# A change to a kernel

A Trainium2 kernel in raw Bass. Each change is traced through the code before it is run; then its result is given, and at the end why.

## The inputs

From the reference program:

~~~python
kernel_name = 'mk_flamingo_gated_d1_seqx_r2_12b81b'
~~~

The reference program's inputs, by name, type and shape:

~~~text
x: float32 [16, 512, 512]
ctx_2048: float32 [16, 512, 1024]
itok_Bx1_68_817: int32 [16, 1]
g_xattn: float32 [1]
g_ffn: float32 [1]
L0_xattn_b: float32 [512]
L0_ffn_w1: float32 [8, 512, 256]
L0_ffn_b1: float32 [8, 256]
L0_ffn_w2: float32 [8, 256, 512]
L0_ffn_b2: float32 [8, 512]
L0_ffn_centroids: float32 [8, 512]
L0_ffn_w_route: float32 [8, 512]
~~~

## The kernel

This version passes the check below. Parts that the changes do not touch are left out, as marked.

~~~python
from contextlib import ExitStack
import concourse.bass as bass
from concourse import mybir
F32 = mybir.dt.float32
F32R = mybir.dt.float32r
I32 = mybir.dt.int32
ALU = mybir.AluOpType
ACT = mybir.ActivationFunctionType
AX = mybir.AxisListType
P = 128
HG = 4
STEPS_IN_BODY = 8
LN_EPS = 1e-5
NORM_EPS = 1e-12
MASK = -1e12
ROUND = float(3 << 22)
RSQRT_BITS = float(0x5F3759DF)
FAR = float(1 << 20)
class Step:
    def __init__(self, rnd, l, groups):
        self.rnd, self.l, self.groups = rnd, l, groups
    def on(self, off):
        return self.rnd is not None or 0 <= self.l + off < self.groups
    def count(self, per, off, k):
        v = per * (self.l + off) + k
        return v if self.rnd is None else self.rnd * (per * STEPS_IN_BODY) + v
    def batch(self, per, off, k):
        v = per * ((self.l + off) // 4) + k
        return v if self.rnd is None else self.rnd * (per * STEPS_IN_BODY // 4) + v
    def pair(self, per, off, k):
        v = per * ((self.l + off) // 2) + k
        return v if self.rnd is None else self.rnd * (per * STEPS_IN_BODY // 2) + v
    def bpair(self, per, off, k):
        v = per * ((self.l + off) // 8) + k
# ... lines 35 to 56 stand in the diff
        for name, off in TURNS:
            if 0 <= n + off < groups:
                table[(n, name)] = k
                k += 1
    return table
def flamingo_kernel(nc, x, ctx_in, lens, g_xattn, g_ffn, b_in, w1, b1, w2, b2, cent, w_route, out):
    B, S, D = x.shape
    E, _, DE = w1.shape
    H = 16
    DH = D // H
    NG = H // HG
    NT = S // P
    G = B * NG
    TOK = B * S
    KD = D // P
    KE = DE // P
    CAP = TOK
    BLK = 512
    LIST = E * CAP
    assert NG == 4 and NT == 4 and S == 512 and D == 512 and B % 2 == 0 and E == 8 and DH == 32
    W3 = 3 * DH
    LN2 = RSQRT_STEPS + 6
    LN1 = RSQRT_STEPS + 10
    turns = turn_table(G)
    per_round = len(TURNS) * STEPS_IN_BODY
    x_d = x.rearrange("b (i p) d -> b p i d", p=P)
    c_d = ctx_in.rearrange("b (i p) d -> b p i d", p=P)
    out_d = out.rearrange("b (i p) d -> b p i d", p=P)
    out_rows = out.rearrange("b s d -> (b s) d")
    xn_d = nc.dram_tensor("xn_rows", (TOK, D), F32).ap()
    bm_d = nc.dram_tensor("bias_mask_rows", (B, 2, S), F32).ap()
    list_d = nc.dram_tensor("expert_lists", (LIST + BLK, 2), I32).ap()
    tab_d = nc.dram_tensor("block_table", (P, 2), I32).ap()
    outer = ExitStack()
    with outer:
        def keep(name, shape, dt=F32):
            return outer.enter_context(nc.sbuf_tensor(name, shape, dt))
        def sem(name):
            return outer.enter_context(nc.semaphore(name))
        ident = keep("ident", [P, P])
        ones = keep("ones", [P, P])
        lower = keep("lower", [P, P])
        msum = keep("msum", [P, E])
        tab = keep("tab", [1, 2 * P + 5], I32)
        hold = keep("hold", [P, 9])
        N_ROUNDS = 2 * P + 4
        with ExitStack() as ctx:
            def sb(name, shape, dt=F32):
                return ctx.enter_context(nc.sbuf_tensor(name, shape, dt))
            def ps(name, shape):
                return ctx.enter_context(nc.psum_tensor(name, shape, F32))
            stA = sb("stA", [P, 4, HG, S], F32R)
            stB = sb("stB", [P, 4, HG, S], F32R)
            rowQ = sb("rowQ", [P, 2, NT, HG, W3], F32R)
            rowK = sb("rowK", [P, 2, NT, HG, W3], F32R)
            xin = sb("xin", [P, 2, NT, D])
            kin = sb("kin", [P, 2, NT, D])
            vin = sb("vin", [P, 2, NT, D])
            xres = sb("xres", [P, 2, NT, D])
# ... lines 116 to 122 stand in the diff
            mv = sb("mv", [P, NT, 2])
            mean = sb("mean", [P, 2, NT])
            varx = sb("varx", [P, NT])
            varx2 = sb("varx2", [P, NT])
            rstd = sb("rstd", [P, 2, NT])
            mx = sb("mx", [P, NT, HG])
            nm = sb("nm", [P, NT, 2, HG], F32R)
            mT = sb("mT", [2 * HG, S], F32R)
            tanh_a = sb("tanh_a", [P, 1])
            tanh_f = sb("tanh_f", [P, 1])
# ... lines 133 to 135 left out
            mvb = sb("mvb", [P, 2])
            rsb = sb("rsb", [P, 2])
            rst = sb("rst", [P, 2])
            varb = sb("varb", [P, 2])
            nrm = sb("nrm", [P, 2])
            lg = sb("lg", [P, 2 * E])
            logit = sb("logit", [P, E])
            top8 = sb("top8", [P, 8])
            mask = sb("mask", [P, 2, E])
            shifted = sb("shifted", [P, 2, E])
            expo = sb("expo", [P, 2, E])
            chosen = sb("chosen", [P, E])
            gsum = sb("gsum", [P, 2])
            e_off = sb("e_off", [P, E])
            token = sb("token", [P, 1])
            slot_f = sb("slot_f", [P, E])
            slot = sb("slot", [P, 2, E], I32)
            entry = sb("entry", [P, 2, E, 2], I32)
# ... lines 154 to 156 left out
            psS, psM, psT, psO, psD = banks[0:2], banks[2:4], banks[4:6], banks[6], banks[7]
            with (nc.sbuf_tensor("len_i", [P, B], I32) as len_i,
# ... lines 159 to 174 left out
                s_dve = sem("setup_dve")
# ... lines 176 to 178 left out
                with nc.Block() as block:
# ... lines 180 to 211 left out
                    def _(dve):
# ... lines 213 to 216 left out
                        dve.tensor_copy(len_f[:, :], len_i[:, :]).then_inc(s_dve, 1)
                        dve.tensor_copy(len_cf[:, 0:1], len_c[:, 0:1]).then_inc(s_dve, 1)
                        dve.tensor_copy(kpos_f, kpos[:, :]).then_inc(s_dve, 1)
                        dve.wait_ge(s_dve, 3)
                        dve.tensor_scalar(live[:, :], len_f[:, :], 1.0, None, ALU.is_ge).then_inc(s_dve, 1)
                        dve.tensor_scalar(len_cf[:, 1:2], len_cf[:, 0:1], 1.0, None, ALU.is_ge).then_inc(s_dve, 1)
                        dve.tensor_scalar(b_all, kpos_f, len_cf[:, 0:1], MASK, ALU.is_ge, ALU.mult).then_inc(s_dve, 1)
                        dve.tensor_tensor_reduce(cen2, cen, cen, 1.0, 0.0, ALU.mult, ALU.add,
                                                 cn[:, 0:1]).then_inc(s_dve, 1)
                        dve.wait_ge(s_dve, 7)
                        dve.tensor_tensor(kpos_f, b_all, b_row, ALU.add).then_inc(s_dve, 1)
                        dve.tensor_scalar(cn[:, 1:2], cn[:, 0:1], NORM_EPS * NORM_EPS, None, ALU.max).then_inc(s_dve, 1)
                        dve.wait_ge(s_dve, 9)
                        dve.tensor_scalar(b_all, kpos_f, len_cf[:, 1:2], None, ALU.mult).then_inc(s_dve, 1)
                        dve.wait_ge(s_dve, 10)
                        dve.tensor_copy(b_split[:, 0, :], b_all).then_inc(s_dve, 1)
                        dve.wait_ge(s_dve, 11)
                        dve.tensor_tensor(b_split[:, 1, :], b_all, b_split[:, 0, :].bitcast(F32),
# ... lines 235 to 241 stand in the diff
                    @block.scalar
                    def _(act):
                        act.wait_ge(s_load, 16 * 7)
                        act.activation(tanh_a[:, :], gates_in[:, 0:1], ACT.Tanh).then_inc(s_act, 1)
                        act.activation(tanh_f[:, :], gates_in[:, 1:2], ACT.Tanh).then_inc(s_act, 1)
                    @block.tensor
                    def _(pe):
                        pe.wait_ge(s_load, 16 * 7)
                        pe.wait_ge(s_pool, 10)
                        pe.wait_ge(s_dve, 15 + RSQRT_STEPS)
                        for k in range(KD):
                            pe.transpose(psT[0][:, 2 * E * k:2 * E * k + E], cen2[:, k * P:(k + 1) * P], ident[0:E, 0:E])
                            last = pe.transpose(psT[0][:, 2 * E * k + E:2 * E * k + 2 * E], wro[:, k * P:(k + 1) * P],
                                                ident[0:E, 0:E])
                        last.then_inc(s_pe, 1)
            s_x = [sem(f"x_loaded{i}") for i in range(2)]
            s_k = [sem(f"k_loaded{i}") for i in range(2)]
            s_v = [sem(f"v_loaded{i}") for i in range(2)]
            s_res = [sem(f"residual_loaded{i}") for i in range(2)]
            s_bm = [sem(f"bias_rows_loaded{i}") for i in range(4)]
            s_md = [sem(f"max_rows_placed{i}") for i in range(2)]
            s_x1 = [sem(f"x1_stored{i}") for i in range(2)]
            s_xns = [sem(f"xn2_stored{i}") for i in range(2)]
            s_list = [sem(f"entries_stored{i}") for i in range(2)]
# ... lines 266 to 272 stand in the diff
            s_stat = sem("ln1_stats")
            s_xg = sem("q_normalised")
            s_hi = sem("hi_parts")
            s_lo = sem("lo_parts")
            s_ln2 = sem("ln2_steps")
            s_route = sem("route_steps")
            s_gexp = sem("gate_exp")
            s_msum = sem("counts_added")
            s_disp = sem("dispatch_steps")
            s_turn = [sem(f"turned{i}") for i in range(2)]
            s_took = [sem(f"turn_taken{i}") for i in range(2)]
            def turn_of(st, name, off=0):
                if st.rnd is None:
                    k = turns[(st.l + off, name)]
                    return k % 2, k // 2
                k = turns[(STEPS_IN_BODY + st.l + off, name)]
                return k % 2, st.rnd * (per_round // 2) + (k // 2 - per_round // 2)
            def put_turn(eng, st, name):
                i, before = turn_of(st, name)
                eng.wait_ge(s_took[i], before)
                return psT[i], s_turn[i]
            def take_turn(eng, st, name):
                i, before = turn_of(st, name)
                eng.wait_ge(s_turn[i], before + 1)
                return psT[i], s_took[i]
# ... lines 298 to 307 left out
            def _(sp):
                def step(st):
                    if st.g() == 0:
                        par = (st.l // 4) % 2
                        if st.on(8):
# ... lines 313 to 315 left out
                            sp.dma_start(xin[:, par, :, :], x_d[bass.ds(b, 1)].rearrange("a p i d -> p (a i) d")).then_inc(s_x[par], 16)
                            sp.dma_start(kin[:, par, :, :], c_d[bass.ds(b, 1), :, :, 0:D].rearrange("a p i d -> p (a i) d")).then_inc(s_k[par], 16)
                        if st.on(0):
                            if st.rnd is not None or st.l >= 8:
                                sp.wait_ge(s_x1[par], st.bpair(16, 0, 0))
                                sp.wait_ge(s_ln2, st.count(LN2, -4, 0))
                            b = st.batch(1, 0, 0)
                            sp.dma_start(xres[:, par, :, :], x_d[bass.ds(b, 1)].rearrange("a p i d -> p (a i) d")).then_inc(s_res[par], 16)
                    if st.g() == 1 and st.on(4):
                        par = (st.l // 4 + 1) % 2
                        if st.rnd is not None or st.l >= 4:
                            sp.wait_ge(s_pv, st.batch(16, 0, 0))
                        b = st.batch(1, 4, 0)
                        sp.dma_start(vin[:, par, :, :], c_d[bass.ds(b, 1), :, :, D:2 * D].rearrange("a p i d -> p (a i) d")).then_inc(s_v[par], 16)
                    if st.on(3):
                        g = st.g(3)
                        if st.rnd is not None or st.l >= 1:
                            sp.wait_ge(s_qk, st.count(16, 0, 0))
                        b = st.batch(1, 3, 0)
                        for j in range(HG):
                            sp.dma_start(stA[96:98, g, j, :].bitcast(F32), bm_d[bass.ds(b, 1)].rearrange("a t s -> (a t) s")).then_inc(s_bm[g], 16)
                    if st.on(1):
                        i, before = turn_of(st, "MT")
                        sp.wait_ge(s_took[i], before + 1)
                        for t in range(2):
# ... lines 341 to 348 stand in the diff
                        sp.wait_ge(s_ln2, st.count(LN2, -4, LN2))
                        t = st.count(1, -4, 0)
                        sp.dma_start(xn_d.rearrange("(t p) d -> t p d", p=P)[bass.ds(t, 1)].rearrange("a p d -> (a p) d"),
                                     xn2[:, st.l % 2, :]).then_inc(s_xns[st.l % 2], 16)
                all_steps(sp, step)
                for i in range(2):
                    sp.wait_ge(s_x1[i], 16 * (B // 2))
                    sp.wait_ge(s_xns[i], 16 * (G // 2))
            @block.gpsimd
            def _(pool):
                def step(st):
                    if st.on(4):
                        r = st.l % 2
                        q3 = rowQ[:, r, :, :, :].rearrange("p i h c -> p (i h) c")
                        k3 = rowK[:, r, :, :, :].rearrange("p i h c -> p (i h) c")
                        pool.wait_ge(s_xg, st.count(4, 4, 4))
                        pool.wait_ge(s_hi, st.count(2, 4, 1))
                        pool.tensor_tensor(q3[:, :, 2 * DH:W3], xg[:, r, :, :].rearrange("p i (h c) -> p (i h) c", c=DH),
                                           q3[:, :, 0:DH].bitcast(F32), ALU.subtract).then_inc(s_lo, 1)
                        kpar = ((st.l + 4) // 4) % 2
                        ksrc = kin[:, kpar, :, st.g() * P:(st.g() + 1) * P]
                        pool.wait_ge(s_hi, st.count(2, 4, 2))
                        pool.tensor_tensor(rowK[:, r, :, :, DH:2 * DH], ksrc.rearrange("p i (h c) -> p i h c", c=DH),
                                           rowK[:, r, :, :, 0:DH].bitcast(F32), ALU.subtract).then_inc(s_lo, 1)
                    if st.on(-6):
                        r = st.l % 2
                        pool.wait_ge(s_disp, st.count(7, -6, 7))
                        if st.rnd is not None:
                            pool.tensor_tensor(hold[:, 3 + r:4 + r], ones[:, 0:1], ones[:, 0:1], ALU.add)
                        for e in range(E):
                            pool.indirect_dma_start(list_d, bass.IndirectOffsetOnAxis(ap=slot[:, r, e:e + 1], axis=0),
                                                    entry[:, r, e, :], None, bounds_check=LIST - 1,
                                                    oob_is_err=False).then_inc(s_list[r], 16)
                all_steps(pool, step)
                for i in range(2):
                    pool.wait_ge(s_list[i], 16 * E * (G // 2))
            @block.scalar
            def _(act):
                def evac_stack(st, k):
                    side, j, g = k % 2, k // 2, st.g(3)
                    if k == 0:
                        if st.rnd is not None or st.l >= 1:
                            act.wait_ge(s_qk, st.count(16, 0, 0))
                    bank, took = take_turn(act, st, f"T{k}")
                    dst = (stB, stA)[side]
                    act.activation(dst[0:W3, g, j, :], bank[0:W3, :], ACT.Copy).then_inc(took, 1)
                def step(st):
                    for s in range(16):
                        u, j = s // 4, s % 4
                        if st.on(0):
                            if j == 0 and (u >= 2 or st.rnd is not None or st.l >= 1):
                                act.wait_ge(s_pv, st.count(4, 0, u - 1))
                            act.wait_ge(s_qk, st.count(16, 0, s + 1))
                            act.activation(prob[:, u % 2, j, :], psS[j % 2][:, :], ACT.Exp).then_inc(s_exp, 1)
                        if j % 2 == 0 and st.on(3):
                            evac_stack(st, 2 * u + j // 2)
                        if s == 1 and st.on(-5):
                            bank, took = take_turn(act, st, "XT")
                            act.activation(xT[:, :, :].rearrange("p k t -> p (k t)"), bank[:, :], ACT.Copy).then_inc(took, 1)
                        if s == 3 and st.on(1):
                            if st.rnd is not None or st.l >= 0:
# ... lines 410 to 415 stand in the diff
                all_steps(act, step)
            @block.tensor
            def _(pe):
                def pv(st, off, u):
                    kt = NT - 1 - u
                    g = st.g(off)
                    vpar = ((st.l + off) // 4) % 2
                    pe.wait_ge(s_exp, st.count(16, off, 4 * u + 4))
# ... lines 424 to 430 stand in the diff
                            lhs = vin[:, vpar, kt, c0:c0 + DH] if w is None else w[:, 0:DH]
                            last = pe.matmul(bank[DH * j:DH * (j + 1), :], lhs, prob[:, u % 2, j, :],
                                             start=(u == 0), stop=(u == NT - 1), skip_group_check=True,
                                             tile_position=(0, DH * j))
                    last.then_inc(s_pv, 1)
                def turn_rows(st, k):
                    side, j = k % 2, k // 2
                    r = (st.l + 3) % 2
                    if k == 0:
                        pe.wait_ge(s_hi, st.count(2, 3, 2))
                        pe.wait_ge(s_lo, st.count(2, 3, 2))
                    bank, done = put_turn(pe, st, f"T{k}")
                    src = (rowQ, rowK)[side]
                    for i in range(NT):
                        last = pe.transpose(bank[0:W3, i * P:(i + 1) * P], src[:, r, i, j, :].bitcast(F32), ident[:, :])
                    last.then_inc(done, 1)
                def step(st):
                    for s in range(16):
                        u, j = s // 4, s % 4
                        if st.on(0):
                            kt, g = NT - 1 - u, st.g()
                            if s == 0:
                                pe.wait_ge(s_md[st.l % 2], st.pair(32, 0, 32))
# ... lines 454 to 457 left out
                        if st.on(2):
                            i, g = s // 4, st.g(2)
                            if s == 0:
                                pe.wait_ge(s_bm[g], st.batch(64, 2, 64))
                                for name in ("T6", "T7"):
                                    b, before = turn_of(st, name, -1)
# ... lines 464 to 468 left out
                        if j == 1:
                            if u > 0 and st.on(0):
                                pv(st, 0, u - 1)
                            if u == 0 and st.on(-1):
                                pv(st, -1, NT - 1)
                        if j % 2 == 0 and st.on(3):
                            turn_rows(st, 2 * u + j // 2)
                        if s == 1 and st.on(-5):
                            pe.wait_ge(s_ln2, st.count(LN2, -5, LN2))
                            bank, done = put_turn(pe, st, "XT")
                            for k in range(KD):
                                last = pe.transpose(bank[:, k * P:(k + 1) * P], xn2[:, (st.l + 1) % 2, k * P:(k + 1) * P], ident[:, :])
                            last.then_inc(done, 1)
                        if s == 3 and st.on(1):
                            pe.wait_ge(s_nm, st.count(2, 1, 2))
                            bank, done = put_turn(pe, st, "MT")
                            for i in range(NT):
                                last = pe.transpose(bank[0:2 * HG, i * P:(i + 1) * P],
                                                    nm[:, i, :, :].rearrange("p t h -> p (t h)").bitcast(F32), ident[:, :])
                            last.then_inc(done, 1)
                        if s == 5 and st.on(-6):
                            pe.wait_ge(s_route, st.count(5, -6, 5))
                            if st.rnd is not None or st.l >= 7:
                                pe.wait_ge(s_msum, st.count(1, -6, 0))
# ... lines 493 to 503 stand in the diff
                            pe.wait_ge(s_took[b], before + 1)
                            bank, done = put_turn(pe, st, "LG")
                            for k in range(KD):
                                last = pe.matmul(bank[:, 0:2 * E], xT[:, k, :], routeT[:, k, :], start=(k == 0), stop=(k == KD - 1))
                            last.then_inc(done, 1)
# ... lines 509 to 581 stand in the diff
                        dve.wait_ge(s_x[par], st.bpair(16, 8, 16))
                    dve.bn_stats(st6[:, i, :], xin[:, par, i, :]).then_inc(s_stat, 1)
# ... lines 584 to 595 stand in the diff
                    r, g, par = st.l % 2, st.g(), ((st.l + 4) // 4) % 2
                    if part == 0:
# ... lines 598 to 607 stand in the diff
                                dve.wait_ge(s_turn[b], before + 1)
                        dve.wait_ge(s_xg, st.count(4, 4, 4))
# ... lines 610 to 621 stand in the diff
                            if s == 0 and (st.rnd is not None or st.l + 2 >= 1):
# ... lines 623 to 661 stand in the diff
                            b, before = turn_of(st, "MT")
                            dve.wait_ge(s_turn[b], before + 1)
                        dve.tensor_scalar(nm[:, :, 0, :], mx[:, :, :], -1.0, None, ALU.mult).then_inc(s_nm, 1)
                        dve.wait_ge(s_nm, st.count(2, 2, 1))
                        dve.scalar_tensor_tensor(out=nm[:, :, 1, :], in0=mx[:, :, :], scalar=-1.0,
                                                 in1=nm[:, :, 0, :].bitcast(F32), op0=ALU.mult, op1=ALU.subtract).then_inc(s_nm, 1)
                all_steps(dve, step)
        with ExitStack() as ctx:
            def sb(name, shape, dt=F32):
                return ctx.enter_context(nc.sbuf_tensor(name, shape, dt))
            def ps(name, shape):
                return ctx.enter_context(nc.psum_tensor(name, shape, F32))
            NS = BLK // P
            w1s = sb("w1s", [P, 2, KD, DE])
            w2s = sb("w2s", [P, 2, KE, D])
            b1s = sb("b1s", [P, 2, KE])
            b2s = sb("b2s", [P, 2, D])
            ids = sb("ids", [P, 2, NS, 2], I32)
            rows = sb("rows_in", [P, 2, NS, D])
# ... lines 681 to 689 left out
            before = sb("before", [P, E])
# ... lines 691 to 699 left out
            with nc.Block() as block:
# ... lines 701 to 707 left out
                def _(dve):
                    done = 0
# ... lines 710 to 725 left out
                    src = 0
                    for k in (1, 2, 4):
                        then(dve.tensor_copy(cum[:, 1 - src, 0:k], cum[:, src, 0:k]))
                        then(dve.tensor_tensor(cum[:, 1 - src, k:E], cum[:, src, k:E], cum[:, src, 0:E - k], ALU.add))
                        src = 1 - src
# ... lines 731 to 772 left out
            with nc.Block() as block:
# ... lines 774 to 824 left out
                def _(pe):
                    with rounds(pe) as r:
                        for h in range(2):
                            pe.wait_ge(f_rows[h], r * (16 * NS))
                            for k in range(KD):
                                pe.wait_ge(f_xs, r * 8 + (4 * h + k - 1) if 4 * h + k >= 1 else r * 8)
                                for c in range(NS):
                                    last = pe.transpose(psT[k % 2][:, c * P:(c + 1) * P], rows[:, h, c, k * P:(k + 1) * P], ident[:, :])
                                last.then_inc(f_xt, 1)
                            pe.wait_ge(f_w[h], r * 64)
                            for m in range(KE):
                                if m == 0:
                                    pe.wait_ge(f_g, r * 4 + 2 * h)
                                for k in range(KD):
                                    if m == 0:
                                        pe.wait_ge(f_xs, r * 8 + (4 * h + k + 1))
                                    last = pe.matmul(psH[m][:, :], w1s[:, h, k, m * P:(m + 1) * P], xTb[:, h, k, :],
# ... lines 842 to 897 left out
~~~

## The check

Each version is built for the chip and then run in the instruction-level simulator with its race detector on. The run must end, and the outputs must be finite and agree with the reference within bounds. A version can fail by a data race, a semaphore race, a deadlock, NaN or inf, wrong values, a read of memory that it has not written, or a refusal by the build. The simulator fills memory that was never written with NaN and refuses most reads of bytes that still belong to an earlier tile.

## Change 1, to the kernel above

~~~diff
--- before.py
+++ after.py
@@ -35,22 +35,24 @@
         return v if self.rnd is None else self.rnd * (per * STEPS_IN_BODY // 8) + v
     def g(self, off=0):
         return (self.l + off) % 4
-TURNS = [("T0", 3), ("XT", -5), ("T1", 3), ("MT", 1), ("T2", 3), ("RK", -6), ("T3", 3), ("OT", -1),
+TURNS = [("T0", 3), ("XT", -5), ("T1", 3), ("MT", 1), ("T2", 3), ("RK", -6), ("DT", -1), ("T3", 3), ("OT", -1),
          ("T4", 3), ("LG", -5), ("T5", 3), ("T6", 3), ("T7", 3)]
 FIRST, LAST = -8, 7
 RSQRT_STEPS = 13
-def rsqrt(dve, y, t, v, done, at):
-    dve.tensor_scalar(y.bitcast(I32), v.bitcast(I32), -0.5, RSQRT_BITS, ALU.mult, ALU.add).then_inc(done, 1)
-    for n in range(3):
-        dve.wait_ge(done, at(4 * n + 1))
-        dve.tensor_tensor(t, y, y, ALU.mult).then_inc(done, 1)
-        dve.wait_ge(done, at(4 * n + 2))
-        dve.tensor_tensor(t, t, v, ALU.mult).then_inc(done, 1)
-        dve.wait_ge(done, at(4 * n + 3))
-        dve.tensor_scalar(t, t, -0.5, 1.5, ALU.mult, ALU.add).then_inc(done, 1)
-        dve.wait_ge(done, at(4 * n + 4))
-        dve.tensor_tensor(y, y, t, ALU.mult).then_inc(done, 1)
-    dve.wait_ge(done, at(RSQRT_STEPS))
+def rsqrt(dve, y, t, v, done, at, first=0, last=RSQRT_STEPS):
+    for k in range(first, last):
+        if k == 0:
+            dve.tensor_scalar(y.bitcast(I32), v.bitcast(I32), -0.5, RSQRT_BITS, ALU.mult, ALU.add).then_inc(done, 1)
+            continue
+        dve.wait_ge(done, at(k))
+        if k % 4 == 1:
+            dve.tensor_tensor(t, y, y, ALU.mult).then_inc(done, 1)
+        elif k % 4 == 2:
+            dve.tensor_tensor(t, t, v, ALU.mult).then_inc(done, 1)
+        elif k % 4 == 3:
+            dve.tensor_scalar(t, t, -0.5, 1.5, ALU.mult, ALU.add).then_inc(done, 1)
+        else:
+            dve.tensor_tensor(y, y, t, ALU.mult).then_inc(done, 1)
 def turn_table(groups):
     table, k = {}, 0
     for n in range(FIRST, groups + LAST):
@@ -116,7 +118,9 @@
             prob = sb("prob", [P, 2, HG, S])
             xg = sb("xg", [P, 2, NT, P])
             attT = sb("attT", [P, 2, S])
-            rden = sb("rden", [P, S])
+            sumT = sb("sumT", [P, 2, S])
+            rsum = sb("rsum", [P, NT, HG])
+            scaled = sb("scaled", [P, NT, P])
             xn2 = sb("xn2", [P, 2, D])
             xT = sb("xT", [P, KD, P])
             st6 = sb("st6", [P, NT, 6])
@@ -235,7 +239,9 @@
                                           ALU.subtract).then_inc(s_dve, 1)
                         dve.tensor_copy(e_off[:, :], eo_i[:, :]).then_inc(s_dve, 1)
                         dve.tensor_copy(token[:, :], tok_i[:, :]).then_inc(s_dve, 1)
+                        dve.wait_ge(s_dve, 14)
                         rsqrt(dve, cn[:, 0:1], cn[:, 2:3], cn[:, 1:2], s_dve, lambda k: 14 + k)
+                        dve.wait_ge(s_dve, 14 + RSQRT_STEPS)
                         dve.tensor_scalar(cen2, cen, cn[:, 0:1], None, ALU.mult).then_inc(s_dve, 1)
                         dve.wait_ge(s_pe, 1)
                         dve.tensor_copy(routeT[:, :, :], psT[0][:, 0:KD * 2 * E].rearrange("p (k e) -> p k e", k=KD)).then_inc(s_dve, 1)
@@ -266,7 +272,9 @@
             s_qk = sem("logits_ready")
             s_exp = sem("probs_ready")
             s_pv = sem("pv_done")
-            s_norm = sem("attention_scaled")
+            s_out = sem("attention_copied")
+            s_rsum = sem("sums_inverted")
+            s_x1a = sem("x1_columns")
             s_m = sem("max_logits_ready")
             s_mx = sem("maxima_taken")
             s_nm = sem("neg_max_split")
@@ -341,8 +349,7 @@
                             sp.dma_start(stB[98 + t:99 + t, st.g(1), :, :].bitcast(F32), mT[HG * t:HG * t + HG, :].bitcast(F32)).then_inc(s_md[(st.l + 1) % 2], 16)
                     if st.g() == 1 and st.on(-5):
                         par = (st.l // 4 + 1) % 2
-                        i, before = turn_of(st, "OT", -1)
-                        sp.wait_ge(s_took[i], before + 1)
+                        sp.wait_ge(s_x1a, st.count(1, -1, 0))
                         b = st.batch(1, -4, 0)
                         sp.dma_start(out_d[bass.ds(b, 1)].rearrange("a p i d -> p (a i) d"), xres[:, par, :, :]).then_inc(s_x1[par], 16)
                     if st.on(-4):
@@ -410,6 +417,14 @@
                                 act.wait_ge(s_md[st.l % 2], st.pair(32, 0, 32))
                             bank, took = take_turn(act, st, "MT")
                             act.activation(mT[:, :], bank[0:2 * HG, :], ACT.Copy).then_inc(took, 1)
+                        if s in (2, 3) and st.on(-1):
+                            if s == 2:
+                                act.wait_ge(s_pv, st.count(4, -1, 4))
+                            if st.rnd is not None or st.l - 1 >= 2:
+                                b, before = turn_of(st, "DT" if s == 2 else "OT", -2)
+                                act.wait_ge(s_turn[b], before + 1)
+                            dst, src = ((sumT, psD), (attT, psO))[s - 2]
+                            act.activation(dst[:, (st.l + 1) % 2, :], src[:, :], ACT.Copy).then_inc(s_out, 1)
                         if s == 15 and st.on(-5):
                             act.wait_ge(s_route, st.count(5, -5, 5))
                             act.activation(expo[:, (st.l + 1) % 2, :], shifted[:, (st.l + 1) % 2, :], ACT.Exp).then_inc(s_gexp, 1)
@@ -424,7 +439,7 @@
                     if u == 0:
                         pe.wait_ge(s_v[vpar], st.bpair(16, off, 16))
                         if st.rnd is not None or st.l + off >= 1:
-                            pe.wait_ge(s_norm, st.count(2, off, 0))
+                            pe.wait_ge(s_out, st.count(2, off, 0))
                     for bank, w in ((psO, None), (psD, ones)):
                         for j in range(HG):
                             c0 = (HG * g + j) * DH
@@ -493,11 +508,12 @@
                             bank, done = put_turn(pe, st, "RK")
                             pe.matmul(bank[:, 0:E], lower[:, :], mask[:, st.l % 2, :], start=True, stop=False)
                             pe.matmul(bank[:, 0:E], ones[:, :], msum[:, :], start=False, stop=True).then_inc(done, 1)
-                        if s == 7 and st.on(-1):
-                            pe.wait_ge(s_norm, st.count(2, -1, 2))
-                            bank, done = put_turn(pe, st, "OT")
+                        if s in (5, 7) and st.on(-1):
+                            name, src = ("DT", sumT) if s == 5 else ("OT", attT)
+                            pe.wait_ge(s_out, st.count(2, -1, 1 if s == 5 else 2))
+                            bank, done = put_turn(pe, st, name)
                             for i in range(NT):
-                                last = pe.transpose(bank[:, i * P:(i + 1) * P], attT[:, (st.l + 1) % 2, i * P:(i + 1) * P], ident[:, :])
+                                last = pe.transpose(bank[:, i * P:(i + 1) * P], src[:, (st.l + 1) % 2, i * P:(i + 1) * P], ident[:, :])
                             last.then_inc(done, 1)
                         if s == 9 and st.on(-5):
                             b, before = turn_of(st, "XT")
@@ -509,73 +525,85 @@
                 all_steps(pe, step)
             @block.vector
             def _(dve):
-                def ln2(st, part):
+                def ln2(st, s):
                     i, par = st.g(), ((st.l + 4) // 4) % 2
                     src = xres[:, par, i, :]
-                    if part == 0:
-                        if st.g() == 0:
-                            b, before = turn_of(st, "OT")
-                            dve.wait_ge(s_took[b], before + 1)
+                    c = lambda k: st.count(LN2, -4, k)
+                    if s == 10:
+                        dve.wait_ge(s_x1a, st.count(1, -1, 1))
                         dve.bn_stats(st6b[:, :], src).then_inc(s_ln2, 1)
-                        dve.wait_ge(s_ln2, st.count(LN2, -4, 1))
+                    if s == 11:
+                        dve.wait_ge(s_ln2, c(1))
                         dve.memset(hold[:, 0:1], 0.0)
                         dve.bn_aggr(mvb[:, :], st6b[:, :]).then_inc(s_ln2, 1)
-                        dve.wait_ge(s_ln2, st.count(LN2, -4, 2))
+                        dve.wait_ge(s_ln2, c(2))
                         dve.tensor_scalar(varb[:, 0:1], mvb[:, 1:2], LN_EPS, None, ALU.add).then_inc(s_ln2, 1)
                         dve.tensor_copy(varb[:, 1:2], mvb[:, 1:2]).then_inc(s_ln2, 1)
-                        dve.wait_ge(s_ln2, st.count(LN2, -4, 4))
-                        rsqrt(dve, rsb[:, :], rst[:, :], varb[:, :], s_ln2, lambda k: st.count(LN2, -4, 4 + k))
-                        dve.tensor_scalar(nrm[:, 1:2], mvb[:, 1:2], rsb[:, 1:2], float(D) ** 0.5, ALU.mult, ALU.mult).then_inc(s_ln2, 1)
-                    else:
+                    if s == 12:
+                        dve.wait_ge(s_ln2, c(4))
+                    if 12 <= s <= 15:
+                        rsqrt(dve, rsb[:, :], rst[:, :], varb[:, :], s_ln2, lambda k: c(4 + k),
+                              (0, 4, 7, 10)[s - 12], (4, 7, 10, RSQRT_STEPS)[s - 12])
+                    if s == 16:
                         if st.rnd is not None or st.l - 4 >= 2:
                             dve.wait_ge(s_xns[st.l % 2], st.pair(16, -4, 0))
-                        dve.wait_ge(s_ln2, st.count(LN2, -4, LN2 - 1))
-                        dve.tensor_scalar(nrm[:, 0:1], nrm[:, 1:2], rsb[:, 0:1], NORM_EPS, ALU.mult, ALU.max)
+                        dve.wait_ge(s_ln2, c(4 + RSQRT_STEPS))
+                        dve.tensor_scalar(nrm[:, 1:2], mvb[:, 1:2], rsb[:, 1:2], float(D) ** 0.5, ALU.mult, ALU.mult).then_inc(s_ln2, 1)
                         dve.tensor_scalar(xn2[:, st.l % 2, :], src, mvb[:, 0:1], rsb[:, 0:1], ALU.subtract, ALU.mult).then_inc(s_ln2, 1)
-                def route(st):
+                        dve.wait_ge(s_ln2, c(LN2 - 2))
+                        dve.tensor_scalar(nrm[:, 0:1], nrm[:, 1:2], rsb[:, 0:1], NORM_EPS, ALU.mult, ALU.max).then_inc(s_ln2, 1)
+                def route(st, s):
                     r = (st.l + 1) % 2
                     c = lambda k: st.count(5, -5, k)
-                    dve.wait_ge(s_ln2, st.count(LN2, -5, LN2))
-                    bank, took = take_turn(dve, st, "LG")
-                    dve.tensor_copy(lg[:, :], bank[:, 0:2 * E]).then_inc(took, 1)
-                    dve.reciprocal(gsum[:, 1:2], nrm[:, 0:1]).then_inc(s_route, 1)
-                    dve.wait_ge(s_route, c(1))
-                    b, before = turn_of(st, "LG")
-                    dve.wait_ge(s_took[b], before + 1)
-                    dve.scalar_tensor_tensor(out=logit[:, :], in0=lg[:, 0:E], scalar=gsum[:, 1:2], in1=lg[:, E:2 * E],
-                                             op0=ALU.mult, op1=ALU.add).then_inc(s_route, 1)
-                    dve.wait_ge(s_route, c(2))
-                    dve.memset(hold[:, 1:2], 0.0)
-                    dve.max(top8[:, :], logit[:, :]).then_inc(s_route, 1)
-                    dve.wait_ge(s_route, c(3))
-                    dve.tensor_scalar(mask[:, r, :], logit[:, :], top8[:, 1:2], None, ALU.is_ge).then_inc(s_route, 1)
-                    dve.tensor_scalar(shifted[:, r, :], logit[:, :], top8[:, 0:1], None, ALU.subtract).then_inc(s_route, 1)
-                def dispatch(st):
+                    if s == 10:
+                        dve.wait_ge(s_ln2, st.count(LN2, -5, LN2))
+                        dve.reciprocal(gsum[:, 1:2], nrm[:, 0:1]).then_inc(s_route, 1)
+                        bank, took = take_turn(dve, st, "LG")
+                        dve.tensor_copy(lg[:, :], bank[:, 0:2 * E]).then_inc(took, 1)
+                    if s == 11:
+                        dve.wait_ge(s_route, c(1))
+                        b, before = turn_of(st, "LG")
+                        dve.wait_ge(s_took[b], before + 1)
+                        dve.scalar_tensor_tensor(out=logit[:, :], in0=lg[:, 0:E], scalar=gsum[:, 1:2], in1=lg[:, E:2 * E],
+                                                 op0=ALU.mult, op1=ALU.add).then_inc(s_route, 1)
+                    if s == 12:
+                        dve.wait_ge(s_route, c(2))
+                        dve.memset(hold[:, 1:2], 0.0)
+                        dve.max(top8[:, :], logit[:, :]).then_inc(s_route, 1)
+                    if s == 13:
+                        dve.wait_ge(s_route, c(3))
+                        dve.tensor_scalar(mask[:, r, :], logit[:, :], top8[:, 1:2], None, ALU.is_ge).then_inc(s_route, 1)
+                        dve.tensor_scalar(shifted[:, r, :], logit[:, :], top8[:, 0:1], None, ALU.subtract).then_inc(s_route, 1)
+                def dispatch(st, s):
                     r = st.l % 2
                     c = lambda k: st.count(7, -6, k)
-                    if st.rnd is not None or st.l - 6 >= 2:
-                        dve.wait_ge(s_list[r], st.pair(16 * E, -6, 0))
-                    if st.rnd is not None or st.l - 6 >= 1:
-                        dve.wait_ge(s_disp, c(0))
-                    dve.wait_ge(s_gexp, st.count(1, -6, 1))
-                    dve.tensor_tensor_reduce(chosen[:, :], expo[:, r, :], mask[:, r, :], 1.0, 0.0, ALU.mult, ALU.add,
-                                             gsum[:, 0:1]).then_inc(s_disp, 1)
-                    bank, took = take_turn(dve, st, "RK")
-                    dve.tensor_tensor(slot_f[:, :], bank[:, 0:E], e_off[:, :], ALU.add).then_inc(took, 1)
-                    dve.wait_ge(s_disp, c(1))
-                    dve.reciprocal(gsum[:, 0:1], gsum[:, 0:1]).then_inc(s_disp, 1)
-                    b, before = turn_of(st, "RK")
-                    dve.wait_ge(s_took[b], before + 1)
-                    dve.tensor_tensor(slot_f[:, :], slot_f[:, :], mask[:, r, :], ALU.mult).then_inc(s_disp, 1)
-                    dve.tensor_tensor(msum[:, :], msum[:, :], mask[:, r, :], ALU.add).then_inc(s_msum, 1)
-                    dve.wait_ge(s_disp, c(2))
-                    dve.tensor_scalar(entry[:, r, :, 1].bitcast(F32), chosen[:, :], gsum[:, 0:1], tanh_f[:, 0:1],
-                                      ALU.mult, ALU.mult).then_inc(s_disp, 1)
-                    dve.wait_ge(s_disp, c(3))
-                    dve.tensor_scalar(slot[:, r, :], slot_f[:, :], FAR, None, ALU.add).then_inc(s_disp, 1)
-                    dve.tensor_scalar(entry[:, r, :, 0], mask[:, r, :], 0.0, token[:, 0:1], ALU.mult, ALU.add).then_inc(s_disp, 1)
-                    dve.wait_ge(s_disp, c(6))
-                    dve.tensor_scalar(token[:, :], token[:, :], float(P), None, ALU.add).then_inc(s_disp, 1)
+                    if s == 5:
+                        if st.rnd is not None or st.l - 6 >= 2:
+                            dve.wait_ge(s_list[r], st.pair(16 * E, -6, 0))
+                        if st.rnd is not None or st.l - 6 >= 1:
+                            dve.wait_ge(s_disp, c(0))
+                        dve.wait_ge(s_gexp, st.count(1, -6, 1))
+                        dve.tensor_tensor_reduce(chosen[:, :], expo[:, r, :], mask[:, r, :], 1.0, 0.0, ALU.mult, ALU.add,
+                                                 gsum[:, 0:1]).then_inc(s_disp, 1)
+                    if s == 6:
+                        bank, took = take_turn(dve, st, "RK")
+                        dve.tensor_tensor(slot_f[:, :], bank[:, 0:E], e_off[:, :], ALU.add).then_inc(took, 1)
+                        dve.wait_ge(s_disp, c(1))
+                        dve.reciprocal(gsum[:, 0:1], gsum[:, 0:1]).then_inc(s_disp, 1)
+                        dve.tensor_tensor(msum[:, :], msum[:, :], mask[:, r, :], ALU.add).then_inc(s_msum, 1)
+                    if s == 7:
+                        b, before = turn_of(st, "RK")
+                        dve.wait_ge(s_took[b], before + 1)
+                        dve.tensor_tensor(slot_f[:, :], slot_f[:, :], mask[:, r, :], ALU.mult).then_inc(s_disp, 1)
+                        dve.wait_ge(s_disp, c(2))
+                        dve.tensor_scalar(entry[:, r, :, 1].bitcast(F32), chosen[:, :], gsum[:, 0:1], tanh_f[:, 0:1],
+                                          ALU.mult, ALU.mult).then_inc(s_disp, 1)
+                    if s == 8:
+                        dve.wait_ge(s_disp, c(3))
+                        dve.tensor_scalar(slot[:, r, :], slot_f[:, :], FAR, None, ALU.add).then_inc(s_disp, 1)
+                        dve.tensor_scalar(entry[:, r, :, 0], mask[:, r, :], 0.0, token[:, 0:1], ALU.mult, ALU.add).then_inc(s_disp, 1)
+                        dve.wait_ge(s_disp, c(6))
+                        dve.tensor_scalar(token[:, :], token[:, :], float(P), None, ALU.add).then_inc(s_disp, 1)
                 def stats(st, i):
                     par = (st.l // 4) % 2
                     if i == 0:
@@ -584,12 +612,19 @@
                     dve.wait_ge(s_stat, st.batch(LN1, 8, 2 * i + 1))
                     dve.memset(hold[:, 2:3], 0.0)
                     dve.bn_aggr(mv[:, i, :], st6[:, i, :]).then_inc(s_stat, 1)
-                    if i == NT - 1:
-                        dve.wait_ge(s_stat, st.batch(LN1, 8, 8))
+                def scale(st, s):
+                    par = (st.l // 4) % 2
+                    c = lambda k: st.batch(LN1, 8, k)
+                    if s == 0:
+                        dve.wait_ge(s_stat, c(8))
                         dve.tensor_copy(mean[:, par, :], mv[:, :, 0])
                         dve.tensor_scalar(varx[:, :], mv[:, :, 1], LN_EPS, None, ALU.add).then_inc(s_stat, 1)
-                        dve.wait_ge(s_stat, st.batch(LN1, 8, 9))
-                        rsqrt(dve, rstd[:, par, :], varx2[:, :], varx[:, :], s_stat, lambda k: st.batch(LN1, 8, 9 + k))
+                    if s == 1:
+                        dve.wait_ge(s_stat, c(9))
+                    if 1 <= s <= RSQRT_STEPS:
+                        rsqrt(dve, rstd[:, par, :], varx2[:, :], varx[:, :], s_stat, lambda k: c(9 + k), s - 1, s)
+                    if s == 14:
+                        dve.wait_ge(s_stat, c(9 + RSQRT_STEPS))
                         dve.tensor_scalar(rstd[:, par, :], rstd[:, par, :], live[:, bass.ds(st.batch(1, 8, 0), 1)],
                                           float(DH) ** -0.5, ALU.mult, ALU.mult).then_inc(s_stat, 1)
                 def rows(st, part):
@@ -598,10 +633,11 @@
                         dve.wait_ge(s_stat, st.batch(LN1, 4, LN1))
                         if st.rnd is not None or st.l + 4 >= 2:
                             dve.wait_ge(s_lo, st.count(2, 3, 0))
-                        for i in range(NT):
+                    if part in (0, 1):
+                        for i in range(2 * part, 2 * part + 2):
                             dve.tensor_scalar(xg[:, r, i, :], xin[:, par, i, g * P:(g + 1) * P], mean[:, par, i:i + 1],
                                               rstd[:, par, i:i + 1], ALU.subtract, ALU.mult).then_inc(s_xg, 1)
-                    if part == 1:
+                    if part == 2:
                         if st.rnd is not None or st.l + 4 >= 2:
                             for name in ("T6", "T7"):
                                 b, before = turn_of(st, name, -1)
@@ -610,12 +646,14 @@
                         dst = rowQ[:, r, :, :, 0:2 * DH].rearrange("p i h (t c) -> p (i h) t c", t=2)
                         src = xg[:, r, :, :].rearrange("p i (h a c) -> p (i h) a c", a=1, c=DH).to_broadcast([P, NT * HG, 2, DH])
                         dve.tensor_copy(dst, src).then_inc(s_hi, 1)
-                    if part == 2:
-                        dve.wait_ge(s_k[par], st.bpair(16, 4, 16))
-                        for t in (0, 2):
-                            ins = dve.tensor_copy(rowK[:, r, :, :, t * DH:(t + 1) * DH],
-                                                  kin[:, par, :, g * P:(g + 1) * P].rearrange("p i (h c) -> p i h c", c=DH))
-                        ins.then_inc(s_hi, 1)
+                    if part in (3, 4):
+                        t = 2 * (part - 3)
+                        if part == 3:
+                            dve.wait_ge(s_k[par], st.bpair(16, 4, 16))
+                        ins = dve.tensor_copy(rowK[:, r, :, :, t * DH:(t + 1) * DH],
+                                              kin[:, par, :, g * P:(g + 1) * P].rearrange("p i (h c) -> p i h c", c=DH))
+                        if part == 4:
+                            ins.then_inc(s_hi, 1)
                 def step(st):
                     for s in range(16):
                         if st.on(2):
@@ -623,39 +661,42 @@
                                 dve.wait_ge(s_nm, st.count(2, 2, 0))
                             dve.wait_ge(s_m, st.count(16, 2, s + 1))
                             dve.tensor_reduce(mx[:, s // 4, s % 4:s % 4 + 1], psM[s % 2][:, :], AX.X, ALU.max).then_inc(s_mx, 1)
-                        if s == 0 and st.on(4):
-                            rows(st, 0)
-                        if s == 1 and st.on(4):
-                            rows(st, 1)
-                        if s == 2 and st.on(-1):
-                            dve.wait_ge(s_pv, st.count(4, -1, 4))
-                            dve.reciprocal(rden[:, :], psD[:, :]).then_inc(s_norm, 1)
-                        if s == 3 and st.on(-1):
-                            dve.wait_ge(s_norm, st.count(2, -1, 1))
-                            if st.rnd is not None or st.l - 1 >= 2:
-                                b, before = turn_of(st, "OT", -2)
-                                dve.wait_ge(s_turn[b], before + 1)
-                            dve.tensor_tensor(attT[:, (st.l + 1) % 2, :], psO[:, :], rden[:, :], ALU.mult).then_inc(s_norm, 1)
-                        if s == 4 and st.on(4):
-                            rows(st, 2)
-                        if s == 6 and st.on(-6):
-                            dispatch(st)
+                        if s <= 4 and st.on(4):
+                            rows(st, s)
+                        if s == 6 and st.on(-1):
+                            bank, took = take_turn(dve, st, "DT")
+                            sums = bank[:, :].rearrange("p (i h c) -> p i h c", i=NT, h=HG)[:, :, :, 0]
+                            dve.reciprocal(rsum[:, :, :], sums).then_inc(took, 1)
+                        if s == 7 and st.on(-1):
+                            b, before = turn_of(st, "DT")
+                            dve.wait_ge(s_took[b], before + 1)
+                            dve.tensor_scalar(rsum[:, :, :], rsum[:, :, :], tanh_a[:, 0:1], None, ALU.mult).then_inc(s_rsum, 1)
+                        if 5 <= s <= 8 and st.on(-6):
+                            dispatch(st, s)
                         if s == 8 and st.on(-1):
+                            dve.wait_ge(s_rsum, st.count(1, -1, 1))
+                            bank, took = take_turn(dve, st, "OT")
+                            each = rsum[:, :, :].rearrange("p i (h a) -> p (i h) a", a=1).to_broadcast([P, NT * HG, DH])
+                            dve.tensor_tensor(scaled[:, :, :].rearrange("p i (h c) -> p (i h) c", h=HG),
+                                              bank[:, :].rearrange("p (h c) -> p h c", c=DH), each, ALU.mult).then_inc(took, 1)
+                        if s == 9 and st.on(-1):
                             g, par = st.g(-1), ((st.l - 1) // 4) % 2
                             if g == 0:
                                 dve.wait_ge(s_res[par], st.bpair(16, -1, 16))
-                            bank, took = take_turn(dve, st, "OT")
+                            b, before = turn_of(st, "OT")
+                            dve.wait_ge(s_took[b], before + 1)
                             dst = xres[:, par, :, g * P:(g + 1) * P]
-                            dve.scalar_tensor_tensor(out=dst, in0=bank[:, :].rearrange("p (i d) -> p i d", i=NT),
-                                                     scalar=tanh_a[:, 0:1], in1=dst, op0=ALU.mult, op1=ALU.add).then_inc(took, 1)
-                        if s == 9 and st.on(-5):
-                            route(st)
-                        if s == 11 and st.on(-4):
-                            ln2(st, 0)
-                        if s == 12 and st.on(-4):
-                            ln2(st, 1)
-                        if s in (13, 14) and st.g() >= 2 and st.on(8 - st.g()):
-                            stats(st, 2 * (st.g() - 2) + s - 13)
+                            dve.tensor_tensor(dst, dst, scaled[:, :, :], ALU.add).then_inc(s_x1a, 1)
+                        if 10 <= s <= 13 and st.on(-5):
+                            route(st, s)
+                        if 10 <= s and st.on(-4):
+                            ln2(st, s)
+                        if st.g() in (1, 2) and s in (13, 14) and st.on(8 - st.g()):
+                            stats(st, 2 * (st.g() - 1) + s - 13)
+                        if st.g() == 3 and s <= 14 and st.on(5):
+                            scale(st, s)
+                    if st.on(-4):
+                        ln2(st, 16)
                     if st.on(2):
                         dve.wait_ge(s_mx, st.count(16, 2, 16))
                         if st.rnd is not None or st.l + 2 >= 1:
~~~

### Trace

1. The diff, in order.
   - TURNS gains ("DT", -1) between RK and T3. `rsqrt` becomes sliceable with `first`/`last` and drops its final wait.
   - SBUF: `rden` goes; `sumT` [P,2,512], `rsum` [P,4,4] and `scaled` [P,4,128] come.
   - Setup: waits of 14 and 14+13 around `rsqrt`.
   - Semaphores: `s_norm` goes; `s_out`, `s_rsum`, `s_x1a` come.
   - SP: the x1 store waits on `s_x1a`.
   - ACT: copies psD to sumT and psO to attT at s = 2, 3.
   - PE: `pv` waits on `s_out`; DT transposes at s = 5, OT at s = 7.
   - DVE: `ln2`, `route`, `dispatch`, LN1 `scale` and `rows` are split over s; DT/OT consumption is rewritten; `ln2(st, 16)` comes after the s loop.

2. Turn order. A full step now has 14 turns: T0=0, XT=1, T1=2, MT=3, T2=4, RK=5, DT=6, T3=7, OT=8, T4=9, LG=10, T5=11, T6=12, T7=13. PE issues T0 at s=0, XT at 1, T1 at 2, MT at 3, T2 at 4, RK then DT at 5, T3 at 6, OT at 7, T4 at 8, LG at 9, T5 at 10, T6 at 12, T7 at 14. The two orders are equal. `per_round` = 112, so `per_round // 2` = 56 and bank parity repeats each round.

3. Can the new DT turn block? DT needs turn 4 (T2) taken, by ACT at s=4, and `s_out` of 2(n-1)+1, from ACT at s=2. ACT at s=2 waits for `s_pv` 4n, which PE posts at its s=1. No wait points forward to PE's s=5, so no cycle appears. OT waits for DT taken: `take_turn(dve, st, "DT")` is at DVE s=6, before OT is taken at s=8. PE's s=7 precedes its s=8, so this closes too.

4. Are psO and psD overwritten too soon? `pv(st, 0, 0)` at PE s=5 waits `s_out >= 2n`; ACT adds two per block, after both copies of block n-1. For n=1 the value is 2, for n=9 it is 18. Each bank has one reader, ACT, so the removed DVE reads leave neither bank shared between DVE and PE.

5. Reuse of sumT/attT slot (l+1)%2. Block l-3 used that slot, and its transposes ran in step l-2. ACT waits `turn_of(st, "DT", -2)` or OT, guarded by `st.l - 1 >= 2`. At l=3 the key is (1, "DT"), which exists because 1-1 >= 0. The WAR closes.

6. DT data and legality. The ones matmuls put the sum of head j on partitions 32j to 32j+31. After transposition the columns i*128+32h+c are equal in c, so `[:, :, :, 0]` picks [P,4,4], the shape of `rsum`. VectorE may read PSUM and each instruction has one PSUM input. `scaled` is [P,16,32] against a broadcast of `rsum`, with a wait on `s_rsum`. xres then waits for OT's took. Operands agree.

7. x1 store. At l=5 SP waits `s_x1a >= 4`, so blocks 0 to 3 are added. ln2 at s=10 waits count(1,-1,1) = l, so block l-1 is in. Both close.

8. LN1 counts. Stats give 8, varx 9, rsqrt 22, the final rstd 23; `LN1 = RSQRT_STEPS + 10` = 23. The stats steps g=1,2 are reached with on(8-g) and scale at g=3 with on(5), each 8 blocks ahead of the batch's g=0. This agrees.

9. dispatch counts: chosen 1, reciprocal 2, slot_f 3, entry weight 4, slot 5, entry token 6, token 7. That is 7 per block, as in `count(7, -6, 7)`. route: reciprocal 1, logit 2, max 3, mask and shifted 4, 5; `count(5, ...)` agrees.

10. ln2 counts. bn_stats 1, bn_aggr 2, the two varb writes 3 and 4. The rsqrt slices (0,4), (4,7), (7,10), (10,13) give 5 to 17. At s=16: `nrm[:, 1:2]` with `.then_inc(s_ln2, 1)` gives 18, `xn2` gives 19, and `nrm[:, 0:1]`, which had no increment before, now has `.then_inc(s_ln2, 1)`: 20. The constant is `LN2 = RSQRT_STEPS + 6` = 19. Hunk offsets around that line shift by exactly the +2 of the first hunk, so no edit touches it. The old code had 18 plus one for xn2 = 19, matching. The new code posts 20 per block against a stride of 19.

11. Does the surplus matter in block 0? `dve.wait_ge(s_ln2, c(LN2 - 2))` is c(17), met once rsqrt ends. The following instruction reads `nrm[:, 1:2]`, whose write posts 18, so the wait does not cover it. The Trainium skill's VectorE page says the DRAIN does not make a same-engine read-after-write safe, although an intervening op, here the xn2 write, removed the stale read measured. This one is therefore weaker on silicon but has no semaphore edge.

12. Block 1. The counter stands at 20 before its bn_stats. `c(1)` = 19+1 = 20 is already met, so bn_aggr is not ordered after bn_stats on `st6b`. At the end nrm[:,1:2] posts 38, xn2 posts 39, nrm[:,0:1] posts 40. PE's XT for block 1 waits `st.count(LN2, -5, LN2)` = 19+19 = 38, which is met by nrm[:,1:2], before xn2 completes. PE then reads `xn2[:, 1, :]` while VectorE writes it. SP's xn2 store waits the same 38. Nothing else orders either reader.

13. Drift grows by one per block. For block 8 the counter starts at 160 while c(0) = 152, so its bn_stats, bn_aggr, varb and early rsqrt waits are met in advance. The PE wait for block 8 is 171, posted after 11 of its increments, in rsqrt, before xn2 is issued. No wait exceeds the posted value, so the surplus cannot hang. All increments come from VectorE in order, so this is a lost ordering of memory rather than two posters on one semaphore.

14. Space: growth is 4 KiB + 64 B (sumT 4, scaled 2, rden -2). Setup buffers are left out, so the total cannot be formed.

15. Weighing: the count error is certain on every schedule. From block 1 it leaves PE and DMA reads of xn2 unordered with the VectorE write, and VectorE steps unordered among themselves. Wrong values or a read of unwritten xn2 would follow from it, but the race detector should meet the unordered access first. The forecast is a data race.

Verdict before the run: it fails with a data race (chance of passing: 4 in 100).

### Result

The version failed with a data race.

~~~text
RaceCondition: Single-core race (core 0)
READ(nrm) without proper synchronization with prior op WRITE(nrm) which is DVE instruction #338, but this READ is only synchronized with DVE instructions through #337.
Prior Instruction I-8975 : DVE TensorScalarPtr wait:S[ln2_steps]>=17 out=[dt.float32@nrm_set+1:[[2, 128], [1, 1]]] in=[dt.float32@mvb_set+1:[[2, 128], [1, 1]], dt.float32@rsb_set+1:[[2, 128], [1, 1]], 22.627416997969522] op0=AluOpType.mult reverse0=False op1=AluOpType.mult reverse1=False apply_transpose=False is_tensor_scalar_addr=False is_scalar_tensor_tensor=False is_tensor_tensor_scan=False negate_second_output=False  update:S[ln2_steps]++1
Current Instruction I-8978 : DVE TensorScalarPtr wait:S[ln2_steps]>=17 out=[dt.float32@nrm_set:[[2, 128], [1, 1]]] in=[dt.float32@nrm_set+1:[[2, 128], [1, 1]], dt.float32@rsb_set:[[2, 128], [1, 1]], 0.000000000001] op0=AluOpType.mult reverse0=False op1=AluOpType.max reverse1=False apply_transpose=False is_tensor_scalar_addr=False is_scalar_tensor_tensor=False is_tensor_tensor_scan=False negate_second_output=False  update:S[ln2_steps]++1
~~~

## Trying a fix

Trace steps 10 and 11 found it: I-8975 (#338) posts 18, yet I-8978 waits only for 17, because `LN2` is one short. Raising it mends every reader. The same change holds a second miscount: `s_x1a` gets G increments, but `ln2` waits for `l` through step G+3. A batch total ends at G.

~~~diff
--- before.py
+++ after.py
@@ -78,5 +78,5 @@
     assert NG == 4 and NT == 4 and S == 512 and D == 512 and B % 2 == 0 and E == 8 and DH == 32
     W3 = 3 * DH
-    LN2 = RSQRT_STEPS + 6
+    LN2 = RSQRT_STEPS + 7
     LN1 = RSQRT_STEPS + 10
     turns = turn_table(G)
@@ -531,5 +531,5 @@
                     c = lambda k: st.count(LN2, -4, k)
                     if s == 10:
-                        dve.wait_ge(s_x1a, st.count(1, -1, 1))
+                        dve.wait_ge(s_x1a, st.batch(4, -4, 4))
                         dve.bn_stats(st6b[:, :], src).then_inc(s_ln2, 1)
                     if s == 11:
~~~

`LN2` = 20 matches the twenty increments, and `c(LN2 - 2)` becomes c(18), which covers the `nrm[:, 1:2]` write; PE and SP then wait for all of a block. `st.batch(4, -4, 4)` equals l at g 0, covers all four additions of the batch that `ln2` reads, and never exceeds G, so steps G+1 to G+3 can end. The left-out step driver and waits keep some risk of another hidden fault, but the printed counts agree. Chance of passing: 87 in 100.

The patched version passed the check.

The pass confirms that twenty increments per block now agree with the constant; the patched version was not run on a chip. The patch cures the count and gives up no part of the change. The `s_x1a` hunk rests on the code: no run tested it alone, and none showed the hang. It adds no excess order: each wait asks for the four additions to the rows it reads. SP's wait for l - 1 stays within G and needs no mending.

## Why change 1 failed

The deciding rule, from the message and the Trainium skill's VectorE page, is that queue order does not complete a write before a later read on the same engine. Before the change, the block total matched the constant, and `nrm[:, 0:1]` had no increment. That page measured one intervening op removing a stale read, and the `xn2` write stands between this pair, so the pair may survive on a chip. The stride would still do harm (not run): PE and SP could read `xn2` of block 1 early, and later blocks' waits are met earlier still.

The second fault, found by reading and shown by no run, has its own rule: a wait must not ask for more than its producer posts in all. Before the change, the wait on the OT turn stood under `st.g() == 0`, which in the drain holds only at step G, where that turn exists. Moved into every step, it outlived its producer.

The trace in hindsight. The forecast of a data race was right, and steps 10 and 11 decided it. Step 7 is false: "ln2 at s=10 waits count(1,-1,1) = l, so block l-1 is in. Both close." In the drain, `st.on(-4)` holds up to l = G+3, but `s_x1a` stops at G, so the waits at G+1, G+2 and G+3 can never be met. The patched version lacks this fault. Step 12's early release of PE and SP agrees with the code but is not shown by the message.

To carry over. When an instruction gains an increment on a counter used with a per-block stride, recount the block against the constant. When a once-per-batch wait becomes per step, evaluate it also in the drain steps, where the producer has stopped.
